# A change to a kernel

A Trainium2 kernel in raw Bass. Each change is traced through the code before it is run; then its result is given, and at the end why.

## The inputs

From the reference program:

~~~python
kernel_name = 'mk_perceiver_d1_seqx_r4_2d76fa'
~~~

The reference program's inputs, by name, type and shape:

~~~text
x: float32 [64, 32, 256]
ctx_1024: float32 [64, 257, 256]
L0_xattn_w_q: float32 [256, 1024]
L0_xattn_w_k: float32 [256, 1024]
L0_xattn_w_v: float32 [256, 1024]
L0_xattn_w_o: float32 [1024, 256]
L0_attn_Wq: float32 [256, 256]
L0_attn_Wk: float32 [256, 256]
L0_attn_Wv: float32 [256, 256]
L0_attn_Wo: float32 [256, 256]
L0_attn_bo: float32 [256]
L0_ffn_w_gate: float32 [704, 256]
L0_ffn_w_up: float32 [704, 256]
L0_ffn_w_down: float32 [256, 704]
~~~

## The kernel

This version passes the check below. Parts that the changes do not touch are left out, as marked.

~~~python
from collections import namedtuple
from contextlib import ExitStack, contextmanager
import concourse.bass as bass
from concourse import mybir
P = 128
ALU = mybir.AluOpType
ACT = mybir.ActivationFunctionType
F32 = mybir.dt.float32
U32 = mybir.dt.uint32
BF16 = mybir.dt.bfloat16
AX_X = mybir.AxisListType.X
LN_EPS = 1e-5
# ... lines 13 to 38 left out
def perceiver_layer(nc, x, ctx_1024, xw_q, xw_k, xw_v, xw_o, sw_q, sw_k, sw_v, sw_o, sb_o,
                    w_gate, w_up, w_down, out):
    B, SQ, D = x.shape
    SK = ctx_1024.shape[1]
    XI = xw_q.shape[1]
    F = w_gate.shape[0]
    H = 16
    XD, SD = XI // H, D // H
# ... lines 47 to 49 left out
    KD = D // P
    XP = XI // P
    FC = -(-F // P)
    FR = F - (FC - 1) * P
# ... lines 54 to 59 left out
    RR = P // RG
    RH = RR // SD
    GH = H // RG
    with ExitStack() as ctx:
        def sb(name, shape, dt=F32):
# ... lines 65 to 67 left out
        banks = ctx.enter_context(nc.psum_tensor("bank", [P, 8, 512], F32))
        bank = [banks[:, i, :] for i in range(4)]
        bank2345, bank45, bank67 = banks[:, 2:6, :], banks[:, 4:6, :], banks[:, 6:8, :]
        x_dram = x.rearrange("b s d -> (b s) d").rearrange("(t p) d -> p t d", p=P)
        out_dram = out.rearrange("b s d -> (b s) d").rearrange("(t p) d -> p t d", p=P)
        y_scratch = nc.dram_tensor("y_scratch", (N, D), F32, kind="Internal").ap()
        ident = sb("ident", [P, P])
# ... lines 75 to 77 left out
        xwo = sb("xwo", [P, XP, D])
        swq, swk, swv, swo = (sb(n, [P, KD, D]) for n in ("swq", "swk", "swv", "swo"))
        bo_rows = sb("bo_rows", [P, D])
        wgT = sb("wgT", [P, KD, F])
        wuT = sb("wuT", [P, KD, F])
        wdT = sb("wdT", [P, FC, D])
# ... lines 84 to 89 left out
        xall = sb("xall", [P, T, D])
        NBLK = 2 * FC * NB + KD * FB
        W0 = 2
        NS = T - 2 - W0
        WB = -(-NBLK // NS)
        WS = WB * QBLK
        w_raw = sb("w_raw", [P, NS * WS])
        w_cur, w_pow, w_xn = sb("w_cur", [P, WS]), sb("w_pow", [P, WS]), sb("w_xn", [P, WS])
        w_amax, w_scale, w_inv = sb("w_amax", [P, WB]), sb("w_scale", [P, WB]), sb("w_inv", [P, WB])
        n_xn = sb("n_xn", [P, D])
# ... lines 100 to 106 left out
        a_o = sb("a_o", [P, D])
        a_oT = sb("a_oT", [P, KD, P])
        a_res = sb("a_res", [P, D])
        f_stats, f_mv, f_ve, f_rstd = sb("f_stats", [P, 6]), sb("f_mv", [P, 2]), sb("f_ve", [P, 1]), \
            sb("f_rstd", [P, 1])
        f_xn = sb("f_xn", [P, D])
        f_grid_x = sb("f_grid_x", [P, D])
        f_amax_x, f_scale_x, f_inv_x = sb("f_amax_x", [P, NB]), sb("f_scale_x", [P, NB]), sb("f_inv_x", [P, NB])
        f_grid = sb("f_grid", [P, F])
        f_amax, f_scale, f_inv = sb("f_amax", [P, FB]), sb("f_scale", [P, FB]), sb("f_inv", [P, FB])
        f_xq = sb("f_xq", [P, D])
        f_xqT = sb("f_xqT", [P, KD, P])
        f_work = sb("f_work", [P, 3, F])
        f_th, f_h, f_hn = (f_work[:, i, :] for i in range(3))
        f_hq = sb("f_hq", [P, F])
        f_out, f_out_late = sb("f_out", [P, D]), sb("f_out_late", [P, D])
# ... lines 123 to 128 left out
        f_hqT = sb("f_hqT", [P, FC, P])
        s_load, s_known = sem("later_weights_loaded"), sem("needs_all_keys_known")
        s_clear = sem("pads_cleared")
        s_n, s_n_st = sem("n_dve_steps"), sem("n_stats_taken")
        s_n_ve, s_n_rstd, s_n_shift = sem("n_var_ready"), sem("n_rstd_ready"), sem("n_shift_ready")
        s_wt, s_wtc = sem("weights_turned"), sem("weights_copied")
        N_PARTS = ((0, T - 3), (T - 3, T), (0, T))
        w_gate_at, w_up_at, w_down_at = 0, FC * D, 2 * FC * D
        SLAB = BT * SK * D // P
        wt_bank = (bank45[:, 0, :], bank45[:, 1, :], bank67[:, 0, :])
        groups = []
        for at, dst in ((w_gate_at, wgT), (w_up_at, wuT)):
            for k in range(KD):
                for c0, c1 in ((0, 4), (4, FC)):
                    n = min(c1 * P, F) - c0 * P
                    groups.append(([(at + c * D + k * P, P, min(P, F - c * P), (c - c0) * P)
                                    for c in range(c0, c1)], P, n, dst[:, k, c0 * P:c0 * P + n]))
        for c0 in range(0, FC, 2):
            for rows, cs in ((P, [c for c in (c0, c0 + 1) if F - c * P >= P]),
# ... lines 148 to 155 stand in the diff
        @contextmanager
        def failed(eng):
            eng.wait_ge(s_known, 1)
            flag = eng.value_load(needs_all_keys[0:1, 0:1], min_val=0, max_val=1)
            name = f"all_keys_{eng.engine.value}"
# ... lines 161 to 166 left out
        def statistics(part, step):
# ... lines 168 to 171 left out
            nc.vector.tensor_scalar(n_ve[:, t0:t1], n_mv[:, t0:t1, 1], LN_EPS, None, ALU.add).then_inc(s_n_ve, 1)
# ... lines 173 to 183 left out
        def weight_slice(w_step, n):
            w_step.begin(n)
            cols = w_raw[:, bass.ds(n * WS, WS)]
            w_step(nc.vector.tensor_scalar(w_cur[:], cols, 1.0, None, ALU.mult))
# ... lines 188 to 190 left out
            round_blocks(nc, w_step, w_xn[:], w_pow[:], w_scale[:], WB,
                         cols.rearrange("p (n e) -> p n e", e=QBLK), s_wq)
            w_step.end()
        def turn_over(n, out):
            for _ in range(n):
                nc.tensor.matmul(out, ident[:], ident[:], start=True, stop=True)
        def cross_attention():
            with ExitStack() as st1:
                def psb(name, shape, dt=F32):
                    return st1.enter_context(nc.sbuf_tensor("x_" + name, shape, dt))
                NAT = 3
                c_first = psb("keys_in_rows", [P, NAT, D])
# ... lines 203 to 206 left out
                xn = psb("xn", [P, D])
# ... lines 208 to 257 left out
                def sp_program(sp):
# ... lines 259 to 272 left out
                    def load_weight(dst, w, done):
                        sp.dma_start(dst[:], w.rearrange("(c p) n -> p c n", p=P)).then_inc(done, 16)
# ... lines 275 to 288 left out
                    for at, w in ((w_gate_at, w_gate), (w_up_at, w_up)):
                        dst = w_raw[:, at:at + FC * D].rearrange("p (c d) -> p c d", c=FC)
                        sp.dma_start(dst[:, 0:FC - 1, :],
                                     w[0:(FC - 1) * P, :].rearrange("(c p) d -> p c d", p=P)).then_inc(s_w, 16)
                        sp.dma_start(dst[0:FR, FC - 1, :], w[(FC - 1) * P:F, :]).then_inc(s_w, 16)
                    sp.dma_start(w_raw[:, w_down_at:w_down_at + KD * F].rearrange("p (c f) -> p c f", c=KD),
# ... lines 295 to 297 left out
                    for dst, w in ((swq, sw_q), (swk, sw_k), (swv, sw_v), (swo, sw_o)):
                        sp.dma_start(dst[:], w.rearrange("(c p) n -> p c n", p=P)).then_inc(s_load, 16)
# ... lines 300 to 309 left out
                def pool_program(pool, rest):
                    def masks():
# ... lines 312 to 314 left out
                        for g in range(HG):
                            rows = slice(g * SQ, (g + 1) * SQ)
                            step(nc.gpsimd.affine_select(out=key_mask[rows, :], in_=key_mask[rows, :],
# ... lines 318 to 322 left out
                    def blanks():
                        if w_down_at + KD * F < w_raw.shape[1]:
                            nc.gpsimd.memset(w_raw[:, w_down_at + KD * F:], 0.0)
                        step(nc.gpsimd.memset(head_rows[:], 1.0))
                        nc.gpsimd.memset(w_raw[FR:P, w_gate_at + (FC - 1) * D:w_gate_at + FC * D], 0.0)
                        nc.gpsimd.memset(w_raw[FR:P, w_up_at + (FC - 1) * D:w_up_at + FC * D], 0.0)\
# ... lines 329 to 337 stand in the diff
                                                     compare_op=ALU.is_ge, fill=NEG_HUGE, base=0,
                                                     pattern=[[0, BT], [1, SQ]], channel_multiplier=-1))
                        step(nc.gpsimd.affine_select(out=key_copies[:], in_=key_copies[:],
                                                     compare_op=ALU.not_equal, fill=1.0, base=0,
                                                     pattern=[[0, H], [1, SQ]], channel_multiplier=-1))
# ... lines 343 to 347 left out
                        while n >= RH:
                            step(nc.gpsimd.tensor_tensor(head_rows[:, 0:n], head_rows[:, 0:n], head_rows[:, n:2 * n],
                                                         ALU.add))
# ... lines 351 to 353 left out
                    step(nc.gpsimd.memset(ident[:], 0.0))
                    nc.gpsimd.affine_select(out=ident[:], in_=ident[:], compare_op=ALU.not_equal, fill=1.0,
                                            base=0, pattern=[[-1, P]], channel_multiplier=1).then_inc(s_ident, 1)
                    step(nc.gpsimd.memset(neg_half[:], -0.5))
                    for part, (t0, t1) in enumerate(PARTS):
# ... lines 359 to 369 left out
                def pe_program(pe, rest):
                    def turn(t):
                        pe.wait_ge(s_xn, t + 1)
                        for k in range(KD):
                            last = nc.tensor.transpose(bank[1][:, k * P:(k + 1) * P], xn[:, k * P:(k + 1) * P],
                                                       ident[:])
                        if isinstance(t, int) and t < NAT:
                            pe.wait_ge(s_c0[0 if t == 0 else 1], 16 * BT)
                            for k in range(KD):
                                last = nc.tensor.transpose(bank[1][:, (KD + k) * P:(KD + k + 1) * P],
                                                           c_first[:, t, k * P:(k + 1) * P], ident[:])
# ... lines 381 to 390 left out
                    def project_k(t):
                        pe.wait_ge(s_tc, t + 1)
                        for j in range(XP):
                            for k in range(KD):
                                last = nc.tensor.matmul(bank[2 + j // 4][:, (j % 4) * P:(j % 4 + 1) * P],
# ... lines 396 to 398 left out
                    def scores(t):
# ... lines 400 to 402 left out
                        for j in range(XP):
                            for b in range(BT):
                                last = nc.tensor.matmul(bank[0][b * SQ:(b + 1) * SQ, j * 2 * SQ:(j + 1) * 2 * SQ],
                                                        qT[:, j, b * SQ:(b + 1) * SQ],
                                                        kb[:, j, b].rearrange("p h k -> p (h k)"),
                                                        start=True, stop=True, tile_position=(0, b * SQ))
                        last.then_inc(s_s, 1)
                    def project_v(t, last_o):
                        if last_o is not None:
                            pe.wait_ge(s_oc, last_o)
                        for half in range(2):
                            for k in range(KD):
                                last = nc.tensor.matmul(bank45[:, half, :], xcT[:, KD + k, :],
# ... lines 416 to 418 left out
                    def weigh(t, spread):
# ... lines 420 to 424 left out
                        for h in range(H):
                            j, half = h // 2, (h % 2) * XD
                            for b in range(BT):
                                rows = slice(b * SQ, (b + 1) * SQ)
                                last = nc.tensor.matmul(bank2345[half:half + XD, b, j * SQ:(j + 1) * SQ],
                                                        v[rows, h * XD:(h + 1) * XD], pT[rows, h, :],
                                                        start=True, stop=True, tile_position=(b * SQ, half))
                        last.then_inc(s_o, 1)
                    def output(t):
                        pe.wait_ge(s_oc, t + 1)
                        for j in range(XP):
                            last = nc.tensor.matmul(bank67[:, 0, 0:D], oT[:, j].rearrange("p b q -> p (b q)"),
# ... lines 437 to 439 left out
                    turn_over(9, bank[2][:, 0:P])
                    turn(0)
                    turn_over(5, bank[2][:, 0:P])
# ... lines 443 to 448 left out
                    for j in range(XP):
                        last = nc.tensor.matmul(bank[1][:, j:j + 1], wk_abs[:, 0, j * P:(j + 1) * P], ones[:, 0:1],
# ... lines 451 to 471 left out
                        tile_step(t)
                    def turn_weights(n0, n1):
                        for n in range(n0, n1):
                            parts, rows, width, dst = groups[n]
# ... lines 476 to 483 stand in the diff
                    pe.wait_ge(s_load, 16 * 5)
                    rest.project_qk(0, None)
                    output(T - 2)
                    pe.wait_ge(s_sh, T)
# ... lines 488 to 495 left out
                    nc.tensor.matmul(bank45[0:XP, 0, 0:2], reach[:], pair_rows[:], start=True, stop=True)\
# ... lines 497 to 503 left out
                    for i in range(2):
                        last = nc.tensor.transpose(bank45[0:1, 1, i * P:(i + 1) * P], tops[:, i:i + 1], ident[:])
# ... lines 506 to 517 left out
                def act_program(act, rest):
                    def turned(src):
                        return src.rearrange("p (k n) -> p k n", n=P)
                    def copy_xc(t):
                        act.wait_ge(s_t, t + 1)
                        if isinstance(t, int) and t < NAT:
                            nc.scalar.copy(xcT[:], turned(bank[1][:])).then_inc(s_tc, 1)
                        else:
                            nc.scalar.copy(xcT[:, 0:KD, :], turned(bank[1][:, 0:D])).then_inc(s_tc, 1)
                    def copy_q(t):
                        act.wait_ge(s_q, t + 1)
                        act.wait_ge(s_qu, t + 1)
                        nc.scalar.copy(qT[:].rearrange("p (a j) n -> p a (j n)", a=2), bank67[:]).then_inc(s_qc, 1)
# ... lines 531 to 533 left out
                    def copy_v(t):
                        act.wait_ge(s_v, t + 1)
                        nc.scalar.copy(v[:].rearrange("p (a n) -> p a n", a=2), bank45[:]).then_inc(s_vc, 1)
                    def copy_o(t):
                        act.wait_ge(s_o, t + 1)
                        nc.scalar.copy(oT[:].rearrange("p j b q -> p b j q"),
                                       bank2345[:, :, 0:XP * SQ].rearrange("p b (j q) -> p b j q", q=SQ))\
                            .then_inc(s_oc, 1)
                    def copy_keys(t, parts):
                        act.wait_ge(s_cn, parts)
                        act.wait_ge(s_v, t)
                        nc.scalar.copy(xcT[:, KD:, :],
                                       call[:, :, bass.ds(t - NAT, 1)].rearrange("p k o b i -> p k (o b i)"))
                    def spread_k(t):
                        act.wait_ge(s_k, t + 1)
                        for i in range(2):
                            rows = slice(i * XD, (i + 1) * XD)
                            last = nc.scalar.copy(kb[rows, 4:8, :, i, :].rearrange("p j b k -> p (j b) k"),
                                                  bank[3][rows, :].rearrange("p (n k) -> p n k", k=SQ))
# ... lines 553 to 566 left out
                    for part, (t0, t1) in enumerate(KPARTS):
# ... lines 568 to 571 left out
                            exp(t + 1)
                            copy_v(t + 1)
                            copy_keys(t + 2, part + 1)
                            copy_xc(t + 2)
                    def copy_weights(n0, n1):
                        for n in range(n0, n1):
                            parts, rows, width, dst = groups[n]
                            act.wait_ge(s_wt, n + 1)
                            nc.scalar.copy(dst, wt_bank[n % len(wt_bank)][0:rows, 0:width]).then_inc(s_wtc, 1)
                    spread_k(T - 1)
                    rest.normalise_n(0)
                    copy_q(T - 1)
                    copy_o(T - 2)
                    rest.copy_xn(0, 1)
                    exp(T - 1)
# ... lines 587 to 593 stand in the diff
                    rest.copy_xn(1)
                    rest.copy_qk(1)
                    rest.copy_oT(0)
                    rest.copy_v(1)
                    rest.normalise_n(2)
# ... lines 599 to 607 left out
                def dve_program(dve, rest):
                    def tile_of(buf, t):
                        return buf[:, bass.ds(t, 1), :].rearrange("p o d -> p (o d)")
                    def normalise(t):
                        nc.vector.tensor_scalar(xn[:], tile_of(xall, t), mv[:, bass.ds(t, 1), 0:1].rearrange(
                            "p o e -> p (o e)"), rstd[:, bass.ds(t, 1)], ALU.subtract, ALU.mult).then_inc(s_xn, 1)
                    def spread_k(t):
                        dve.wait_ge(s_k, t + 1)
                        for i in range(2):
                            rows = slice(i * XD, (i + 1) * XD)
                            last = nc.vector.tensor_copy(kb[rows, 0:4, :, i, :].rearrange("p j b k -> p (j b) k"),
                                                         bank[2][rows, :].rearrange("p (n k) -> p n k", k=SQ))
                        last.then_inc(s_kc, 1)
                    def softmax_shift(t):
                        dve.wait_ge(s_s, t + 1)
                        step(nc.vector.scalar_tensor_tensor(
                            out=pr[:], in0=bank[0][:].rearrange("p (h k) -> p h k", h=H), scalar=XD ** -0.5,
                            in1=key_mask[:, 0:SQ].unsqueeze(1).to_broadcast([P, H, SQ]),
                            op0=ALU.mult, op1=ALU.add))
                        step(nc.vector.tensor_reduce(pm[:], pr[:], AX_X, ALU.max))
                        nc.vector.tensor_tensor(pr[:], pr[:], pm[:].unsqueeze(2).to_broadcast([P, H, SQ]),
# ... lines 629 to 643 left out
                    def softmax_divide(t):
                        dve.wait_ge(s_e, t + 1)
                        step(nc.vector.tensor_reduce(psum_[:], pr[:], AX_X, ALU.add))
                        step(nc.vector.reciprocal(pinv[:], psum_[:]))
                        step(nc.vector.tensor_tensor(pr[:], pr[:], pinv[:].unsqueeze(2).to_broadcast([P, H, SQ]),
# ... lines 649 to 651 left out
                    def add_residual(t):
                        dve.wait_ge(s_y, t + 1)
                        nc.vector.tensor_tensor(tile_of(xall, t), bank67[:, 0, 0:D], tile_of(xall, t),
                                                ALU.add).then_inc(s_x1, 1)
                    def take_stats(t):
                        dve.wait_ge(s_x1, t + 2)
                        nc.vector.bn_stats(n_stats[:, bass.ds(t, 1), :].rearrange("p o e -> p (o e)"), tile_of(xall, t))\
# ... lines 659 to 718 left out
                    nc.vector.tensor_copy(reach[:], bank[1][:, 0:XP]).then_inc(s_colc, 1)
# ... lines 720 to 788 left out
        def all_keys():
            with ExitStack() as st1:
# ... lines 791 to 864 left out
                def pe_program(pe):
# ... lines 866 to 875 left out
                    with pe.Fori(0, B) as b:
# ... lines 877 to 909 left out
                        def scores(g):
                            for r in range(HG):
                                h = g * HG + r
                                last = nc.tensor.matmul(bank[1 + g % 2][r * SQ:(r + 1) * SQ, 0:SK], qz[:, h, :],
                                                        kT[:, h // 2, :], start=True, stop=True,
                                                        tile_position=(0, r * SQ))
# ... lines 916 to 943 left out
                def act_program(act):
# ... lines 945 to 951 left out
                    with act.Fori(0, B) as b:
                        act.wait_ge(s_ct, b + 2)
                        nc.scalar.copy(ctxT[:], keys[:, :, 0:SK]).then_inc(s_cc, 1)
                        for n in range(NKV):
                            act.wait_ge(s_kv, b * NKV + n + 1)
                            if n < XP:
                                nc.scalar.copy(kT[:, n, :], bank45[:, n % 2, 0:SK]).then_inc(s_kvc, 1)
                            else:
                                c, half = divmod(n - XP, 2)
                                m = crows(c)
                                nc.scalar.copy(v[0:m, c, half * VH:(half + 1) * VH],
                                               bank45[0:m, n % 2, 0:VH]).then_inc(s_kvc, 1)
# ... lines 964 to 978 left out
                        nc.scalar.copy(y[:], bank67[0:SQ, 1, 0:D]).then_inc(s_yc, 1)
                    act.wait_ge(s_n_shift, 3)
                def dve_program(dve):
# ... lines 982 to 990 left out
                    nc.vector.tensor_scalar(ve[:], mv[:, :, 1], LN_EPS, None, ALU.add).then_inc(s_ve, 1)
# ... lines 992 to 1001 left out
                    with dve.Fori(0, B) as b:
                        step.begin(b)
                        dve.wait_ge(s_q, b + 1)
                        for half in range(2):
                            rows = slice(half * XD, (half + 1) * XD)
                            nc.vector.tensor_copy(
                                qz[rows, :, :].rearrange("p (j o) q -> p o j q", o=2)[:, half],
                                bank[0][rows, 0:XP * SQ].rearrange("p (j q) -> p j q", j=XP)).then_inc(s_qc, 1)
                        for g in range(G):
                            dve.wait_ge(s_s, b * G + g + 1)
                            step(nc.vector.scalar_tensor_tensor(out=sc[:, g % 2, :], in0=bank[1 + g % 2][:, 0:SK],
                                                                scalar=XD ** -0.5, in1=key_mask[:],
                                                                op0=ALU.mult, op1=ALU.add))
# ... lines 1015 to 1023 left out
                    nc.vector.tensor_tensor(xall[:].rearrange("p t d -> p (t d)"),
                                            xall[:].rearrange("p t d -> p (t d)"),
                                            xnT[:].rearrange("p k n -> p (k n)"), ALU.add).then_inc(s_x1, 1)
# ... lines 1027 to 1041 left out
        def layer():
# ... lines 1043 to 1061 left out
            s_f_d, s_f_out, s_stored = sem("f_down"), sem("f_out_ready"), sem("out_stored")
# ... lines 1063 to 1071 left out
                    step(at + t, t >= 0, t >= 1, t >= 2, False)
                with eng.Fori(at + 3, at + T - 1) as t:
                    step(t, True, True, True, True)
            score_at = 512 - GH * SQ
            def score_banks(first):
                return banks[:, first:first + RG, score_at:512]
            heads_as_scored = [j * HT + g * RH + i for g in range(RG) for j in range(KD) for i in range(RH)]
            h_bank = (bank[2], bank[0][:, 2 * P:])
            down_bank, late_down_bank = bank45[:, 1, 2 * P:2 * P + D], bank[3][:, 0:D]
            def sp_parts(sp, at):
                def steps():
                    sp.sem_inc(s_stored, 16)
                    with sp.Fori(at, at + T - 2) as t:
                        sp.wait_ge(s_f_out, t + 2)
                        sp.dma_start(out_dram[:, bass.ds(t - at, 1), :].rearrange("p o d -> p (o d)"),
                                     f_out[:]).then_inc(s_stored, 16)
                    if at == 0:
                        mark(sp)
                    sp.wait_ge(s_f_out, at + T)
                    sp.dma_start(out_dram[:, T - 2, :], f_out_late[:]).then_inc(s_stored, 16)
                def last():
                    sp.wait_ge(s_l_out, 1)
                    sp.dma_start(out_dram[:, T - 1, :], f_out[:]).then_inc(s_l_stored, 16)
                    sp.wait_ge(s_stored, 16 * T)
                    sp.wait_ge(s_l_stored, 16)
                def settle():
                    sp.wait_ge(s_f_hq, at + T)
                    sp.wait_ge(s_f_out, at + T)
                    sp.wait_ge(s_stored, 16 * (at + T))
                return SpParts(steps, last, settle)
            def pool_parts(pool, at):
# ... lines 1103 to 1105 left out
                def rescale_x(t):
# ... lines 1107 to 1109 left out
                    nc.gpsimd.tensor_tensor(f_xq[:].rearrange("p (n e) -> p n e", e=QBLK),
                                            f_xn[:].rearrange("p (n e) -> p n e", e=QBLK),
                                            f_scale_x[:].unsqueeze(2).to_broadcast([P, NB, QBLK]),
                                            ALU.mult).then_inc(s_f_xq, 1)
                def residual(t):
                    pool.wait_ge(s_x2, t + 1)
                    nc.gpsimd.tensor_tensor(a_res[:], xall[:, bass.ds(t - at, 1), :].rearrange("p o d -> p (o d)"),
                                            bo_rows[:], ALU.add).then_inc(s_a_res, 1)
# ... lines 1118 to 1124 left out
                def steps(first):
# ... lines 1126 to 1130 left out
                    for n in range(2):
                        pool.wait_ge(s_late_hr, 2 * (at // T) + n + 1)
                        pool.wait_ge(s_f_ht, at + T - 3 + n)
                        nc.gpsimd.tensor_tensor(f_hq[:].rearrange("p (n e) -> p n e", e=QBLK),
                                                f_hn.rearrange("p (n e) -> p n e", e=QBLK),
                                                f_scale[:].unsqueeze(2).to_broadcast([P, FB, QBLK]),
                                                ALU.mult).then_inc(s_f_hq, 1)
                return PoolParts(residual, steps)
            def pe_parts(pe, at):
                def scores(t, first=2):
# ... lines 1141 to 1148 left out
                    for j in range(KD):
                        for b in range(BT):
                            for g in range(RG):
                                rows = slice(g * RR, (g + 1) * RR)
                                last = nc.tensor.matmul(
                                    score_bank[b * SQ:(b + 1) * SQ, g, j * RH * SQ:(j + 1) * RH * SQ],
                                    a_qT[rows, j, b * SQ:(b + 1) * SQ],
                                    a_kb[rows, j, b].rearrange("p h k -> p (h k)"),
                                    start=False, stop=(j == KD - 1), tile_position=(g * RR, b * SQ))
                    last.then_inc(s_a_s, 1)
                def turn_h(t, shifted, turned):
                    if shifted is not None:
                        pe.wait_ge(s_a_sh, shifted)
                    if turned is not None:
                        pe.wait_ge(s_n_xc, turned)
                    pe.wait_ge(s_f_hq, t + 1)
# ... lines 1165 to 1173 stand in the diff
                        pe.wait_ge(s_a_sh, shifted)
                    pe.wait_ge(s_n_xn, t + 1)
                    for k in range(KD):
                        last = nc.tensor.transpose(bank[to][:, k * P:(k + 1) * P], n_xn[:, k * P:(k + 1) * P],
                                                   ident[:])
                    last.then_inc(s_n_xt, 1)
                def down_product(t, gated):
                    pe.wait_ge(s_f_hc, t + 1)
                    pe.wait_ge(s_f_out, t + 1)
                    if gated is not None:
# ... lines 1184 to 1192 stand in the diff
                    nc.tensor.matmul(late_down_bank, ident[:], xall[:, t - at, :], start=True, stop=False)
                def late_down(t):
                    open_late_down(t)
                    pe.wait_ge(s_f_hc, t + 1)
                    multiply_down(late_down_bank, 0, FC, False).then_inc(s_f_d, 1)
                def turn_xq(t, into=None):
                    if into is None:
                        into = bank67[:, 1, :]
                        pe.wait_ge(s_a_vc, t + 3)
                    pe.wait_ge(s_f_xq, t + 1)
                    for k in range(KD):
                        last = nc.tensor.transpose(into[:, k * P:(k + 1) * P], f_xq[:, k * P:(k + 1) * P], ident[:])
                    last.then_inc(s_f_xt, 1)
                def multiply_x(w, dst, done):
                    for k in range(KD):
                        for c0, c1 in ((0, 512), (512, F)):
                            last = nc.tensor.matmul(dst[:, c0 // 512, 0:c1 - c0], f_xqT[:, k, :],
                                                    w[:, k, c0:c1], start=(k == 0), stop=(k == KD - 1))
                    last.then_inc(done, 1)
                def gate(t, added):
                    pe.wait_ge(s_f_xc, t + 1)
                    if isinstance(t, int) and t == at:
                        pe.wait_ge(s_wtc, len(groups))
                    else:
                        pe.wait_ge(s_f_h, t)
                    if added is not None:
                        pe.wait_ge(s_f_out, added)
                    multiply_x(wgT, bank45, s_f_g)
                def up():
                    multiply_x(wuT, bank67, s_f_u)
                def values(t):
# ... lines 1224 to 1227 left out
                    for n, h in enumerate(heads_as_scored):
                        for b in range(BT):
                            rows = slice(b * SQ, (b + 1) * SQ)
                            last = nc.tensor.matmul(bank[1][rows, h * (SD + 1):(h + 1) * (SD + 1)],
                                                    a_sT[rows, n, :], a_v[rows, h, :], start=True, stop=True,
                                                    tile_position=(b * SQ, b * SQ))
                    last.then_inc(s_a_o, 1)
                def project_qk(t, shifted):
# ... lines 1236 to 1238 left out
                    for c, (w, j) in enumerate(((swq, 0), (swq, 1), (swk, 0), (swk, 1))):
                        for k in range(KD):
                            last = nc.tensor.matmul(bank[3][:, c * P:(c + 1) * P], w[:, k, j * P:(j + 1) * P],
                                                    n_xnT[:, k, :], start=(k == 0), stop=(k == KD - 1))
                    last.then_inc(s_a_qk, 1)
                def project_v(t, hidden):
                    if hidden is not None:
                        pe.wait_ge(s_f_h, hidden)
                    for k in range(KD):
                        last = nc.tensor.matmul(bank67[:, 1, D:2 * D], n_xnT[:, k, :], swv[:, k, :],
                                                start=(k == 0), stop=(k == KD - 1))
                    last.then_inc(s_a_v, 1)
                def turn_o(t):
                    pe.wait_ge(s_a_oc, t + 1)
                    for k in range(KD):
                        last = nc.tensor.transpose(bank[0][:, k * P:(k + 1) * P], a_o[:, k * P:(k + 1) * P],
                                                   ident[:])
                    last.then_inc(s_a_ot, 1)
                def output(t):
                    pe.wait_ge(s_a_otc, t + 1)
                    for k in range(KD):
                        last = nc.tensor.matmul(bank[1][:, 0:D], a_oT[:, k, :], swo[:, k, :],
# ... lines 1261 to 1283 left out
                def drain():
# ... lines 1285 to 1293 left out
                    turn_over(3, late_down_bank[:, 0:P])
                    turn_o(t)
                    turn_over(3, late_down_bank[:, 0:P])
# ... lines 1297 to 1303 left out
                    turn_xq(t, bank[1])
                    turn_over(9, bank[2][:, 0:P])
# ... lines 1306 to 1313 left out
                    turn_over(7, bank[1][:, 0:P])
# ... lines 1315 to 1317 left out
                def last():
# ... lines 1319 to 1322 left out
                    multiply_down(late_down_bank, 0, 2, False)
                    pe.wait_ge(s_f_hq, T)
                    turn_hidden(s_l_ht, 4, FC)
                    multiply_down(late_down_bank, 2, 4)
                    pe.wait_ge(s_l_hc, 2)
                    multiply_down(late_down_bank, 4, FC).then_inc(s_l_d, 1)
                def recount():
                    pe.sem_inc(s_f_ht, 1)
                    pe.sem_inc(s_f_d, 1)
                def settle():
                    pe.wait_ge(s_l_hq, at // T + 1)
                    pe.wait_ge(s_f_hq, at + T)
                    pe.wait_ge(s_f_out, at + T)
                return PeParts(scores, turn_xn, project_qk, values, project_v, turn_o, output, steps, last, recount, settle)
            def act_parts(act, at):
# ... lines 1338 to 1340 left out
                    return 1 if isinstance(t, int) and t < 3 else 2
                def turned(src, n):
                    return src.rearrange("p (k n) -> p k n", n=P)[:, 0:n, :]
                def copy_h(t):
                    act.wait_ge(s_f_ht, t + 1)
# ... lines 1346 to 1353 stand in the diff
                        act.wait_ge(s_n_xt, t)
                    nc.scalar.activation(n_xn[:], xall[:, bass.ds(t - at, 1), :].rearrange("p o d -> p (o d)"),
                                         ACT.Identity, bias=n_shift[:, bass.ds(t - at, 1)],
                                         scale=n_rstd[:, bass.ds(t - at, 1)]).then_inc(s_n_xn, 1)
                def copy_xn(t, at_bank=0):
                    act.wait_ge(s_n_xt, t + 1)
                    nc.scalar.copy(n_xnT[:], turned(bank[at_bank][:, :], KD)).then_inc(s_n_xc, 1)
# ... lines 1361 to 1363 left out
                def copy_xq(t, source=bank67[:, 1, :]):
                    act.wait_ge(s_f_xt, t + 1)
                    nc.scalar.copy(f_xqT[:], turned(source, KD)).then_inc(s_f_xc, 1)
                def tanh(t):
                    act.wait_ge(s_f_g, t + 1)
                    nc.scalar.activation(f_th, bank45[:].rearrange("p a n -> p (a n)")[:, 0:F], ACT.Tanh,
# ... lines 1370 to 1375 left out
                def copy_qk(t):
                    act.wait_ge(s_a_qk, t + 1)
                    nc.scalar.mul(a_qT[:], turned(bank[3][:, :], KD), D ** -0.5).then_inc(s_a_qc, 1)
                    for i in range(RH):
                        last = nc.scalar.activation(
                            a_kb[:, :, :, i, :], bank[3][:, KD * P:].rearrange("p (j b k) -> p j b k", j=KD, b=BT),
                            ACT.Copy, scale=turn_rows[:, i:i + 1])
                    last.then_inc(s_a_kb, 1)
                def copy_v(t):
                    act.wait_ge(s_a_v, t + 1)
                    nc.scalar.copy(a_v[:, :, 0:SD], bank67[:, 1, D:2 * D].rearrange("p (h d) -> p h d", h=H))\
                        .then_inc(s_a_vc, 1)
                def copy_oT(t):
                    act.wait_ge(s_a_ot, t + 1)
                    nc.scalar.copy(a_oT[:], turned(bank[0][:, :], KD)).then_inc(s_a_otc, 1)
# ... lines 1391 to 1411 left out
                def copy_out(t, into):
                    act.wait_ge(s_f_d, t + 1)
                    nc.scalar.copy(into, late_down_bank).then_inc(s_f_out, 1)
                def drain():
# ... lines 1416 to 1424 left out
                    copy_out(t - 3, f_out[:])
# ... lines 1426 to 1428 left out
                    copy_xq(t, bank[1])
# ... lines 1430 to 1436 left out
                    copy_out(t - 2, f_out[:])
# ... lines 1438 to 1443 left out
                def last():
                    act.wait_ge(s_l_ht, 1)
                    nc.scalar.copy(f_hqT[:, 0:4, :], turned(h_bank[0][:, :], 4)).then_inc(s_l_hc, 1)
# ... lines 1447 to 1450 left out
                    nc.scalar.copy(f_out[:], late_down_bank).then_inc(s_l_out, 1)
# ... lines 1452 to 1456 left out
            def dve_parts(dve, at):
# ... lines 1458 to 1461 left out
                last_step = Chain(dve, s_l_f, F_STEPS + 2)
                def tile_of(t):
                    return xall[:, bass.ds(t - at, 1), :].rearrange("p o d -> p (o d)")
                def blocks(a):
                    return a.rearrange("p (n e) -> p n e", e=QBLK)
                def add_out(t):
                    dve.wait_ge(s_f_d, t + 1)
                    dve.wait_ge(s_stored, 16 * t + 16)
                    nc.vector.tensor_tensor(f_out[:], down_bank, tile_of(t), ALU.add).then_inc(s_f_out, 1)
                def a_scores(first):
                    return score_banks(first).rearrange("p g (n k) -> p g n k", k=SQ)
                a_top = a_m[:].rearrange("p (g n) -> p g n", g=RG)
                def take_max(t, first=2):
                    a_step.begin(t)
                    dve.wait_ge(s_a_s, t + 1)
                    a_step.later(nc.vector.tensor_reduce(a_top, a_scores(first), AX_X, ALU.max))
                def subtract_max(first=2):
                    a_step.sync()
                    nc.vector.tensor_tensor(a_s[:].rearrange("p (g n) k -> p g n k", g=RG), a_scores(first),
                                            a_top.unsqueeze(3).to_broadcast([P, RG, GH, SQ]),
# ... lines 1482 to 1485 left out
                def divide(t):
                    dve.wait_ge(s_a_o, t + 1)
                    heads = bank[1][:, 0:H * (SD + 1)].rearrange("p (h d) -> p h d", h=H)
                    a_step(nc.vector.reciprocal(a_inv[:].unsqueeze(2), heads[:, :, SD:SD + 1]))
                    nc.vector.tensor_tensor(a_o[:].rearrange("p (h d) -> p h d", h=H), heads[:, :, 0:SD],
                                            a_inv[:].unsqueeze(2).to_broadcast([P, H, SD]),
                                            ALU.mult).then_inc(s_a_oc, 1)
                    a_step.end()
                def add_attention(t):
# ... lines 1495 to 1497 left out
                    x_step.later(nc.vector.tensor_tensor(tile_of(t), bank[1][:, 0:D], a_res[:], ALU.add))
                def row_moments():
                    x_step.sync()
                    dve.sem_inc(s_x2, 1)
                    x_step(nc.vector.bn_stats(f_stats[:], tile_of(x_step.tile)))
                    dve.sem_inc(s_f_st, 1)
                    x_step(nc.vector.bn_aggr(f_mv[:], f_stats[:]))
                    nc.vector.tensor_scalar(f_ve[:], f_mv[:, 1:2], LN_EPS, None, ALU.add).then_inc(s_f_ve, 1)
                def scale_x(t, first):
# ... lines 1507 to 1509 left out
                    x_step(nc.vector.tensor_scalar(f_xn[:], tile_of(t), f_mv[:, 0:1], f_rstd[:],
# ... lines 1511 to 1523 left out
                def gate_h(steps, t):
                    dve.wait_ge(s_f_th, t + 1)
                    steps.later(nc.vector.scalar_tensor_tensor(
                        out=f_h, in0=f_th, scalar=1.0,
                        in1=bank45[:].rearrange("p a n -> p (a n)")[:, 0:F], op0=ALU.add, op1=ALU.mult))
                def raise_h(steps, t):
                    steps.sync()
                    dve.wait_ge(s_f_u, t + 1)
                    steps.later(nc.vector.scalar_tensor_tensor(
                        out=f_h, in0=f_h, scalar=0.5,
                        in1=bank67[:].rearrange("p a n -> p (a n)")[:, 0:F], op0=ALU.mult, op1=ALU.mult))
# ... lines 1535 to 1548 left out
                def quantise_h(steps):
                    rescale(nc, steps, blocks(f_hn), f_scale[:], FB, blocks(f_hq[:]), s_f_hq)
# ... lines 1551 to 1648 left out
                def begin():
                    dve.sem_inc(s_f_out, 1)
# ... lines 1651 to 1745 left out
def rescale(nc, step, xn, scale, nb, out, done):
    step.sync()
    nc.vector.tensor_tensor(out, xn, scale.unsqueeze(2).to_broadcast([P, nb, QBLK]), ALU.mult).then_inc(done, 1)
# ... lines 1749 to 1768 left out
    for i, (shape, dtype) in enumerate(_OUTS):
# ... lines 1770 to 1773 left out
    got = tuple(r.results[0][f"out_{i}_dram"] for i in range(len(_OUTS)))
    return got[0]
~~~

## The check

Each version is built for the chip and then run in the instruction-level simulator with its race detector on. The run must end, and the outputs must be finite and agree with the reference within bounds. A version can fail by a data race, a semaphore race, a deadlock, NaN or inf, wrong values, a read of memory that it has not written, or a refusal by the build. The simulator fills memory that was never written with NaN and refuses most reads of bytes that still belong to an earlier tile. The race detector takes semaphore waits and drains, with what follows from them, as order. Queue order serves between TensorE's matmuls and transposes, except in the row-tile case below; on another engine it does not order a compute instruction's write after an earlier compute instruction's read, whatever the distance. It also counts as data races, when nothing orders them, two engines on one PSUM bank and 32-partition quadrant, reads included; two matmuls from different row tiles of one tiling mode into one bank and quadrant; and two Pool instructions in which different Q7 cores both read or both write the same 16 partitions, the cores being counted from each operand's start partition. A wait on an engine's compute instruction covers its earlier compute instructions. Most reads of SBUF or PSUM bytes last written under another tensor's name are refused, padding included.

## Change 1, to the kernel above

~~~diff
--- before.py
+++ after.py
@@ -148,8 +148,11 @@
                              (FR, [c for c in (c0, c0 + 1) if F - c * P < P])):
                 if cs:
                     groups.append(([(w_down_at + k * F + c * P, rows, P, (i * KD + k) * P)
-                                    for i, c in enumerate(cs) for k in range(KD)], rows, len(cs) * D,
-                                   wdT[0:rows, cs[0]:cs[-1] + 1, :].rearrange("p c d -> p (c d)")))
+                                    for i, c in enumerate(cs) for k in range(KD)], P, len(cs) * D,
+                                   wdT[:, cs[0]:cs[-1] + 1, :].rearrange("p c d -> p (c d)")))
+        assert 2 * FR == P
+        def both_halves(src):
+            return src.unsqueeze(1).to_broadcast([src.shape[0], 2, FR])
         ahead = {}
         def mark(eng):
             ahead[eng.engine] = eng.mark_branch_hint_location()
@@ -329,9 +332,7 @@
                             .then_inc(s_zeroed, 1)
                         pool.wait_ge(s_zeroed, 1)
                         nc.gpsimd.memset(tops[:], 0.0).then_inc(s_const_ready, 1)
-                        nc.gpsimd.memset(wdT[:, FC - 1, :], 0.0).then_inc(s_clear, 1)
                         nc.gpsimd.memset(a_v[:], 1.0).then_inc(s_clear, 1)
-                        nc.gpsimd.memset(f_hqT[:], 0.0).then_inc(s_clear, 1)
                         nc.gpsimd.memset(key_copies[:], 0.0)
                         step(nc.gpsimd.memset(causal_rows[:], 0.0))
                         step(nc.gpsimd.affine_select(out=causal_rows[0:SQ], in_=causal_rows[0:SQ],
@@ -476,8 +477,10 @@
                             if n >= len(wt_bank):
                                 pe.wait_ge(s_wtc, n + 1 - len(wt_bank))
                             for src, m, r, col in parts:
-                                last = nc.tensor.transpose(wt_bank[n % len(wt_bank)][0:m, col:col + r],
-                                                           w_raw[0:r, src:src + m], ident[0:r, 0:r])
+                                rows_in = w_raw[0:r, src:src + m]
+                                last = nc.tensor.transpose(wt_bank[n % len(wt_bank)][:, col:col + r],
+                                                           rows_in if m == P else both_halves(rows_in),
+                                                           ident[0:r, 0:r])
                             last.then_inc(s_wt, 1)
                     rest.turn_xn(0, None, 1)
                     project_v(T - 1, T - 1)
@@ -587,7 +590,7 @@
                     copy_v(T - 1)
                     rest.copy_qk(0)
                     rest.normalise_n(1)
-                    act.wait_ge(s_clear, 3)
+                    act.wait_ge(s_clear, 1)
                     rest.exp(0)
                     rest.copy_v(0)
                     copy_o(T - 1)
@@ -1165,9 +1168,9 @@
                     turn_hidden(s_f_ht)
                 def turn_hidden(done, c0=0, c1=FC):
                     for c in range(c0, c1):
-                        m = P if c < FC - 1 else FR
-                        last = nc.tensor.transpose(h_bank[c // 4][0:m, (c % 4) * P:(c % 4 + 1) * P],
-                                                   f_hq[:, c * P:c * P + m], ident[:])
+                        cols = f_hq[:, c * P:min((c + 1) * P, F)]
+                        last = nc.tensor.transpose(h_bank[c // 4][:, (c % 4) * P:(c % 4 + 1) * P],
+                                                   cols if c < FC - 1 else both_halves(cols), ident[:])
                     last.then_inc(done, 1)
                 def turn_xn(t, shifted=None, to=0):
                     if shifted is not None:
@@ -1184,9 +1187,14 @@
                         pe.wait_ge(s_f_h, gated)
                     multiply_down(down_bank).then_inc(s_f_d, 1)
                 def multiply_down(into, c0=0, c1=FC, opens=True):
-                    for c in range(c0, c1):
+                    for c in range(c0, min(c1, FC - 1)):
                         last = nc.tensor.matmul(into, f_hqT[:, c, :], wdT[:, c, :],
-                                                start=(opens and c == 0), stop=(c == FC - 1))
+                                                start=(opens and c == 0), stop=False)
+                    if c1 == FC:
+                        for i in range(2):
+                            rows, cols = slice(i * FR, (i + 1) * FR), slice(i * D // 2, (i + 1) * D // 2)
+                            last = nc.tensor.matmul(into[:, cols], f_hqT[rows, FC - 1, :], wdT[rows, FC - 1, cols],
+                                                    start=False, stop=True, tile_position=(i * FR, 0))
                     return last
                 def open_late_down(t):
                     pe.wait_ge(s_f_out, t + 1)
@@ -1346,8 +1354,7 @@
                     copy_late_chunks()
                     nc.scalar.copy(f_hqT[:, 0:4, :], turned(h_bank[0][:, :], 4)).then_inc(s_f_hc, 1)
                 def copy_late_chunks():
-                    nc.scalar.copy(f_hqT[:, 4:FC - 1, :], turned(h_bank[1], FC - 5))
-                    return nc.scalar.copy(f_hqT[0:FR, FC - 1, :], h_bank[1][0:FR, (FC - 5) * P:(FC - 4) * P])
+                    return nc.scalar.copy(f_hqT[:, 4:FC, :], turned(h_bank[1], FC - 4))
                 def normalise_n(t):
                     act.wait_ge(s_n_shift, shifts_for(t))
                     if not (isinstance(t, int) and t == at):
~~~

### Trace

1. The hunks in order.
 - Groups: the down-weight groups now carry `P` rows. Their destination is `wdT[:, cs[0]:cs[-1] + 1, :]`. `assert 2 * FR == P` and `both_halves` are new.
 - Pool: the memsets of `wdT[:, FC - 1, :]` and `f_hqT` go, and with them two of the three printed increments of `s_clear`.
 - `turn_weights`: the output is all 128 partitions of a `wt_bank`; short pieces are read through `both_halves`.
 - ScalarE: the wait on `s_clear` drops from 3 to 1.
 - `turn_hidden`: the last chunk of `f_hq` is doubled into `h_bank`.
 - `multiply_down`: the last chunk becomes two matmuls on row tiles, each into half the columns of `into`.
 - `copy_late_chunks`: one copy of `f_hqT[:, 4:FC, :]`.

2. Sizes. `project_qk` uses output chunks `j` of 0 and 1 and fills 4·128 columns of `bank[3]`, with `KD` chunks in `turned(bank[3][:, :], KD)` for q. So KD = 2 and D = 256, which also fits `down_bank = bank45[:, 1, 2 * P:2 * P + D]`, columns 256 to 511. The new assert demands FR = 64. `h_bank[1]` is `bank[0][:, 2 * P:]`, 256 columns, hence room for chunks 4 and 5; FC = 6 and F = 704 fit this and `(512, F)`. `F = w_gate.shape[0]` is 704 by the list of inputs, so the assert holds.

3. Down-weight groups. For c0 = 0 and 2, the full chunks give cs = [0,1] and [2,3]. For c0 = 4, `rows = P` gives cs = [4] and `rows = FR` gives cs = [5]. The last has two parts, k = 0 and 1, with m = 64, r = 128 and columns 0 and 128. The input becomes `[128, 2, 64]` with a zero step, 128 stationary columns, so the output is 128 partitions by 128 columns. Partition 64 + i holds the same value as partition i. The ScalarE copy `wt_bank[n % len(wt_bank)][0:rows, 0:width]` with rows = 128 and width = 256 writes all of `wdT[:, 5, :]`. No old pad remains unwritten.

4. Gate and up groups. Their parts are `(…, P, min(P, F - c * P), …)`: m is 128 always, and r is 64 for the last chunk. `rows_in if m == P` therefore leaves them unchanged, and their output partitions were already `0:128`. This closes.

5. Is the doubled operand legal? It starts at partition 0, steps one row in dim 0, and repeats only within the free dimension: 2 × 64 elements with steps 0 and 1. The Trainium skill's SBUF page says partitions come from dim 0 alone and later dims are element steps along the partition; this obeys it. The fp32 output of 128 columns stays in one bank. Whether the builder's transpose accepts a three-dimensional input is not visible in the printed lines; no printed line shows a refusal.

6. Semaphore `s_clear`. Of the three printed increments, only `nc.gpsimd.memset(a_v[:], 1.0).then_inc(s_clear, 1)` is left. `act.wait_ge(s_clear, 1)` then matches one increment, and it stands before `rest.copy_v(0)`, which writes columns `0:SD` of `a_v`. The column of ones at SD stays from the memset. The count is right, with no deadlock and no choice of increments.

7. Does anything still need zeros in `f_hqT`? The old copy filled only `[0:FR, FC - 1]`, and the K = 128 matmul read the rest, hence the memset. Now `f_hqT[:, 4:FC, :]` takes `turned(h_bank[1], FC - 4)`, 2 chunks of 128 columns from 256. `turn_hidden` writes chunk 5 over 128 partitions from `f_hq[:, 640:704]` twice. In the last tile, `turn_hidden(s_l_ht, 4, FC)` writes both chunks as well. Every byte read has been written in this scheme, under the same name.

8. `multiply_down` arithmetic, full call with c0 = 0, c1 = 6. The loop takes c = 0 to 4, K = 128, `start` true only at c = 0. Then:
 - i = 0: rows 0–63, columns 0–127 of `into`, `tile_position=(0, 0)`.
 - i = 1: rows 64–127, columns 128–255, `tile_position=(64, 0)`.
Both use `start=False`. Rows 64–127 repeat rows 0–63 in both operands, so each column half gets the complete last-chunk product. The bits of all 256 columns are set by c = 0, so by the bits alone both halves would accumulate.

9. Partial calls. `multiply_down(late_down_bank, 0, 2, False)` runs c = 0, 1. `(2, 4)` runs c = 2, 3, with `start` false because c is not 0. `(4, FC)` runs c = 4, then the pair. `open_late_down` opens that group with `start=True`. Every chunk is counted once, and `last` is the i = 1 matmul, which carries the increment. Values close.

10. Which banks do the two row-tile matmuls write? Question: can they overlap? `down_bank` is bank 5, columns 256–511; i = 0 writes bank 5, columns 256–383, and i = 1 bank 5, columns 384–511. Each has stationary operand `f_hqT[rows, FC - 1, :]` of 64 × 128, so each outputs partitions 0–127, all four quadrants. Bank and quadrants coincide; only columns differ. `late_down_bank` has the same shape in bank 3, columns 0–127 and 128–255.

11. What orders them? Both are on the TensorE queue, issued back to back, with no wait between. They use row groups 0–63 and 64–127 of the same 64-row tiling. The Trainium skill's PSUM page states that different row tiles may not access one PSUM bank at the same time, that software must synchronise them, and that two such TensorE writes into one bank × quadrant raise a collision. Disjoint columns do not help. The check names exactly this pair as a data race, and queue order is excepted across row tiles.

12. Do other tiled matmuls share this shape? `score_bank[b * SQ:(b + 1) * SQ, g, …]` gives row tile g its own bank. `weigh` gives row tile b its own bank through `bank2345[half:half + XD, b, …]`. `values` uses `tile_position=(b * SQ, b * SQ)`, so different row tiles land on different partitions. Each separates row tiles by bank or quadrant; the new pair has neither separation. The K = 128 matmul of c = 4 before the pair is in another tiling mode and is not the conflict.

13. Weighing. The padding, the `s_clear` count, the duplicated halves and the accumulation bits hold. The shape of the broadcast transpose input is the only open point about the build. The conflict of step 11 occurs in every complete down product, on every schedule, from the first one. The forecast is a data race: a PSUM bank conflict between the two row-tile matmuls in `multiply_down`.

Verdict before the run: it fails with a data race (chance of passing: 4 in 100).

### Result

The version was refused by the build.

~~~text
AssertionError: matmul: the stationary operand (lhsT) lowers to [[4608, 128], [0, 2], [1, 64]], which must be a [K, M] pattern with exactly one free dimension (got 3 dims including the partition dim); slice or rearrange lhsT so its free dims merge (the compiler back end: "RHS AP can only have one free dimension")
  line 1688, in perceiver_layer: @block.tensor
  line 1691, in _: cross_pe(pe, rest)
  line 518, in pe_program: turn_weights(6, len(groups))
  line 481, in turn_weights: last = nc.tensor.transpose(wt_bank[n % len(wt_bank)][:, col:col + r],
~~~

## Trying a fix

The message refuses a stationary operand [[4608, 128], [0, 2], [1, 64]]: two free dimensions where one is allowed. `transpose` uses its input as that operand, and `both_halves` inserts a zero-step dimension of count 2 before FR = 64 columns, so they cannot merge. The short down-weight piece in `turn_weights` sets it off; `turn_hidden` has the same slip. A repair needs two 64-column stationary loads, one per output half. Matmuls by `ident` with column tiles 0 and 64 supply them, as `scores` already places outputs. Steps 10 and 11 also found a hidden fault: both row tiles of `multiply_down` write all quadrants of one bank. Splitting token partitions instead of output columns, with tiles (0, 0) and (64, 64) as in `values`, separates them and keeps the doubled rows useful.

~~~diff
--- before.py
+++ after.py
@@ -152,6 +152,9 @@
                                    wdT[:, cs[0]:cs[-1] + 1, :].rearrange("p c d -> p (c d)")))
         assert 2 * FR == P
-        def both_halves(src):
-            return src.unsqueeze(1).to_broadcast([src.shape[0], 2, FR])
+        def turn_to_both_halves(into, src):
+            for i in range(2):
+                last = nc.tensor.matmul(into[i * FR:(i + 1) * FR, :], src, ident[:], start=True, stop=True,
+                                        tile_position=(0, i * FR))
+            return last
         ahead = {}
         def mark(eng):
@@ -479,7 +482,9 @@
                             for src, m, r, col in parts:
                                 rows_in = w_raw[0:r, src:src + m]
-                                last = nc.tensor.transpose(wt_bank[n % len(wt_bank)][:, col:col + r],
-                                                           rows_in if m == P else both_halves(rows_in),
-                                                           ident[0:r, 0:r])
+                                into = wt_bank[n % len(wt_bank)][:, col:col + r]
+                                if m == P:
+                                    last = nc.tensor.transpose(into, rows_in, ident[0:r, 0:r])
+                                else:
+                                    last = turn_to_both_halves(into, rows_in)
                             last.then_inc(s_wt, 1)
                     rest.turn_xn(0, None, 1)
@@ -1170,6 +1175,9 @@
                     for c in range(c0, c1):
                         cols = f_hq[:, c * P:min((c + 1) * P, F)]
-                        last = nc.tensor.transpose(h_bank[c // 4][:, (c % 4) * P:(c % 4 + 1) * P],
-                                                   cols if c < FC - 1 else both_halves(cols), ident[:])
+                        into = h_bank[c // 4][:, (c % 4) * P:(c % 4 + 1) * P]
+                        if c < FC - 1:
+                            last = nc.tensor.transpose(into, cols, ident[:])
+                        else:
+                            last = turn_to_both_halves(into, cols)
                     last.then_inc(done, 1)
                 def turn_xn(t, shifted=None, to=0):
@@ -1193,7 +1201,7 @@
                     if c1 == FC:
                         for i in range(2):
-                            rows, cols = slice(i * FR, (i + 1) * FR), slice(i * D // 2, (i + 1) * D // 2)
-                            last = nc.tensor.matmul(into[:, cols], f_hqT[rows, FC - 1, :], wdT[rows, FC - 1, cols],
-                                                    start=False, stop=True, tile_position=(i * FR, 0))
+                            rows = slice(i * FR, (i + 1) * FR)
+                            last = nc.tensor.matmul(into[rows, :], f_hqT[rows, FC - 1, rows], wdT[rows, FC - 1, :],
+                                                    start=False, stop=True, tile_position=(i * FR, i * FR))
                     return last
                 def open_late_down(t):
~~~

Each stationary operand now has one free dimension of 64 columns, and the two outputs fill all 128 partitions. The down pair writes quadrants 0 and 1, then 2 and 3, so the row tiles no longer meet; each output element gets the last 64-row product once. The remaining risks are the order between the 128-row matmul and the row tiles that accumulate after it, and left-out waits tied to the removed clears. The printed `values` and `scores` support the tile placements, so a pass is likely. Chance of passing: 80 in 100.

The patched version passed the check.

The run confirms that the build accepts the two 64-column operands and that the patched version passes; it was not run on a chip. The patch cures the fault for the check. It gives up the single transpose for each short piece and the split by output columns. No run tested the hunk in `multiply_down` alone. "A repair needs two 64-column stationary loads" is too strong: the 64 columns could first be copied twice, side by side, into SBUF, and one load of those 128 contiguous columns would then fill both halves.

## Why change 1 failed

The deciding rule comes from the build's message: lhsT may have one free dimension. The Trainium skill's TensorE page gives a transpose as `out = in.T @ identity` and a matmul as `lhsT.T @ rhs`, so the data is that operand. Before the change, the slices `w_raw[0:r, src:src + m]` and `f_hq[:, c * P:c * P + m]` each had one contiguous free dimension.

On a chip. The build refuses this version, so no program exists and nothing reaches a chip.

The trace in hindsight. Step 3 is wrong where it takes the input `[128, 2, 64]` with a zero step as a loadable set of 128 stationary columns and derives a full output from it. Step 5 stopped short: it tested `both_halves` against the partition rule of the SBUF page and left the builder's answer open with "no printed line shows a refusal". That shape deserved to rank as the first risk. Step 13 wrongly counts the duplicated halves among the things that hold, and its forecast places a run-time fault ahead of a build fault. Its conflict "in every complete down product" never occurs in this version, since none is run.

The second fault, in steps 10 and 11, stands by the stated check and the PSUM page, but no run showed it, because the build stopped first. The patched version avoids it: `into[rows, :]` with `tile_position=(i * FR, i * FR)` gives each row tile its own 64 output partitions, hence its own quadrants of the bank.

To carry over. When a change puts a broadcast or rearranged view into the input of a TensorE transpose or the lhsT of a matmul, write out its [step, count] pairs and check that the free dimensions merge into one. Weigh such a build question before any fault that needs a run.
